# A change to a kernel

A Trainium2 kernel in raw Bass. Each change is traced through the code before it is run; then its result is given, and at the end why.

## The inputs

The reference program's inputs, by name, type and shape:

~~~text
x: float32 [64, 128, 256]
ctx_1024: float32 [64, 128, 256]
g_xattn: float32 [2]
g_ffn: float32 [2]
L0_ffn_w1: float32 [1024, 256]
L0_ffn_conv_w: float32 [1024, 1, 3]
L0_ffn_conv_b: float32 [1024]
L0_ffn_w2: float32 [256, 1024]
L1_xattn_Wq: float32 [256, 256]
L1_xattn_Wk: float32 [256, 256]
L1_xattn_Wv: float32 [256, 256]
L1_ffn_gate_weight: float32 [8, 256]
L1_ffn_e_score_correction_bias: float32 [8]
L1_ffn_gate_proj: float32 [8, 128, 256]
L1_ffn_up_proj: float32 [8, 128, 256]
L1_ffn_down_proj: float32 [8, 256, 128]
~~~

## The kernel

This version passes the check below. Parts that the changes do not touch are left out, as marked.

~~~python
from contextlib import ExitStack
import concourse.bass as bass
from concourse import mybir
F32 = mybir.dt.float32
F16 = mybir.dt.float16
ALU = mybir.AluOpType
ACT = mybir.ActivationFunctionType
AX = mybir.AxisListType
P = 128
TILES = 64
D = 256
DC = D // P
HEADS = 16
DH = D // HEADS
SLOT = 4 * DH
VW = 2 * DH
HG = 4
NG = HEADS // HG
PAIRS = HEADS // 2
UNROLL = 8
HID = 1024
HC = HID // P
GT = 4
GROUPS = TILES // GT
GW = GT * P
EXPERTS = 8
EGROUPS = 4
TOP = 2
WS = 32.0
# ... lines 30 to 32 left out
def reach(engine, semaphore, value):
    if isinstance(value, int) and value <= 0:
        return
    engine.wait_ge(semaphore, value)
def run_steps(engine, step, period, head, count, tail, first=0):
    for i in range(first, head):
        step(i, i % period)
    with engine.Fori(head // period, count // period) as j:
        for u in range(period):
            step(j * period + u, u)
    for i in range(count, count + tail):
        step(i, i % period)
def head_of(g, k):
    return 8 * (g // 2) + 2 * k + g % 2, g % 2
def inside(t, count):
    return not isinstance(t, int) or 0 <= t < count
# ... lines 49 to 52 left out
def start_stage(nc, io, m, sem, fill_constants, make_spread):
# ... lines 54 to 57 left out
    steps = deviation_signals(sem, "first")
    x_view = io["x"].rearrange("b s d -> s b d")
    ctx_view = io["ctx_1024"].rearrange("b s d -> s b d")
    with nc.Block() as block:
        @block.sync
        def _(sp):
            def load_x(c):
                a, b = X_CUTS[c:c + 2]
                sp.dma_start(m.x[:, a:b, :], x_view[:, a:b, :]).then_inc(x_in[c], 16)
            def load_ctx(c):
                a, b = CTX_CUTS[c:c + 2]
                sp.dma_start(m.ctx[:, a:b, :], ctx_view[:, a:b, :]).then_inc(m.ctx_in[c], 16)
# ... lines 70 to 76 left out
        def _(act):
            act.dma_start(m.gates[:, 0:2], io["g_xattn"].rearrange("(a n) -> a n", a=1).broadcast_to([P, 2])).then_inc(gates_in, 16)
            act.dma_start(m.gates[:, 2:4], io["g_ffn"].rearrange("(a n) -> a n", a=1).broadcast_to([P, 2])).then_inc(gates_in, 16)
# ... lines 80 to 84 left out
        def _(pool):
            nc.gpsimd.memset(m.ident32[:, :], 1.0).then_inc(const_made, 1)
            pool.wait_ge(const_made, 1)
            nc.gpsimd.affine_select(out=m.ident32[:, :], in_=m.ident32[:, :], pattern=[[-1, P]], compare_op=ALU.is_equal,
                                    fill=0.0, base=0, channel_multiplier=1).then_inc(const_made, 1)
            pool.wait_ge(const_made, 2)
            nc.gpsimd.tensor_copy(m.ident16[:, :], m.ident32[:, :]).then_inc(const_made, 1)
# ... lines 92 to 95 left out
        def _(dve):
# ... lines 97 to 104 left out
def deviation_signals(sem, name):
    steps = Shared()
    steps.joined, steps.biased, steps.rooted, steps.inverted = (sem(f"{name}_{n}") for n in ("joined", "biased", "rooted", "inverted"))
    return steps
def deviation_chain(nc, dve, m, steps):
    even_mean, even_dev, odd_mean, odd_dev = (m.stats[:, :, k] for k in (1, 2, 4, 5))
    nc.vector.tensor_tensor(m.mean2[:, :], even_mean, odd_mean, ALU.add).then_inc(steps.joined, 1)
    nc.vector.tensor_tensor(m.root[:, :], even_mean, odd_mean, ALU.subtract).then_inc(steps.joined, 1)
# ... lines 113 to 127 left out
def deviation_stage(nc, m, sem, name, start_loads=None):
    steps = deviation_signals(sem, name)
    with nc.Block() as block:
        if start_loads is not None:
            @block.sync
            def _(sp):
                start_loads(sp)
        @block.vector
        def _(dve):
            deviation_chain(nc, dve, m, steps)
        @block.scalar
        def _(act):
            deviation_root(nc, act, m, steps)
def projection_weights(nc, io, m, w_hi, w_lo, psum, make_spread, sem):
    with ExitStack() as ctx:
# ... lines 143 to 145 left out
        loaded, hi_ok, lo_ok, turned, copied = (sem(f"proj_{n}") for n in ("loaded", "hi_ok", "lo_ok", "turned", "copied"))
        def start_loads(sp):
            for n, name in enumerate(("L1_xattn_Wq", "L1_xattn_Wk", "L1_xattn_Wv")):
                sp.dma_start(raw[:, n, :, :], io[name].rearrange("(c p) d -> p c d", p=P)).then_inc(loaded, 16)
        deviation_stage(nc, m, sem, "deviation", start_loads)
        block = ctx.enter_context(nc.Block())
        @block.vector
        def _(dve):
            dve.wait_ge(loaded, 48)
            dve.wait_ge(hi_ok, 1)
            nc.vector.scalar_tensor_tensor(out=lo[:], in0=raw[:], scalar=WS, in1=hi[:], op0=ALU.mult, op1=ALU.subtract).then_inc(lo_ok, 1)
# ... lines 157 to 162 left out
        def _(act):
            act.wait_ge(loaded, 48)
            nc.scalar.activation(hi[:], raw[:], ACT.Copy, scale=WS).then_inc(hi_ok, 1)
        @block.gpsimd
        def _(pool):
            make_spread(pool)
        @block.tensor
        def _(pe):
            for n in range(4):
                pe.wait_ge((hi_ok, lo_ok)[n // 2], 1)
# ... lines 173 to 178 left out
def recycle(nc, held):
    nc.clear_and_free_semaphores(held)
    with nc.Block() as block:
        @block.sync
        def _(sp):
            sp.nop()
def attention_stage(nc, io, m, layer, sem_scope):
    L = layer
    scale = WS if layer else 1.0
    TL, SL, EL, VL = (n + L for n in (1, 2, 3, 4))
    FL, last_lag = VL + 1, VL + 2
    head = UNROLL * (-(-last_lag // UNROLL))
    with ExitStack() as ctx:
        held = []
        ctx.callback(recycle, nc, held)
        def sem(name):
            held.append(nc.alloc_semaphore(f"a{layer}_{name}"))
            return held[-1]
        def sb(name, shape, dt):
            return ctx.enter_context(nc.sbuf_tensor(f"a{layer}_{name}", shape, dt))
        def bank(name, dt=F32):
            return ctx.enter_context(nc.psum_tensor(f"a{layer}_{name}", [P, 2048 // (4 if dt == F32 else 2)], dt))
        def banks(name):
            return ctx.enter_context(nc.psum_tensor(f"a{layer}_{name}", [P, 2 * HG * P], F32))
# ... lines 203 to 208 left out
        spread_made = sem("spread_made")
        def make_spread(pool):
            nc.gpsimd.memset(spread[:], scale * scale).then_inc(spread_made, 1)
            pool.wait_ge(spread_made, 1)
            nc.gpsimd.affine_select(out=spread[:], in_=spread[:], pattern=[[-1, PAIRS], [0, P]],
                                    compare_op=ALU.is_equal, fill=0.0, base=0, channel_multiplier=1).then_inc(spread_made, 1)
            pool.wait_ge(spread_made, 2)
            nc.gpsimd.affine_select(out=spread[:], in_=spread[:], pattern=[[-1, PAIRS], [0, P]],
                                    compare_op=ALU.not_equal, fill=scale * scale, base=-SLOT, channel_multiplier=1).then_inc(spread_made, 1)
            pool.wait_ge(spread_made, 3)
        if layer:
            w_hi, w_lo = sb("w_hi", [P, DC, 3 * D], F16), sb("w_lo", [P, DC, 3 * D], F16)
            halves = [score[:, n * HG * P:(n + 1) * HG * P].bitcast(F16) for n in range(2)]
            projection_weights(nc, io, m, w_hi, w_lo, halves, make_spread, sem)
# ... lines 223 to 241 left out
        gate = sb("gate", [P, 1], F32)
# ... lines 243 to 247 left out
        made, nf_ok, qh_ok, ql_ok, kh_ok, kl_ok = (sem(n) for n in ("made", "nf_ok", "qh_ok", "ql_ok", "kh_ok", "kl_ok"))
        q_turn, k_turn, m_turn = sem("q_turn"), sem("k_turn"), sem("m_turn")
        q_copied, k_copied, m_copied = sem("q_copied"), sem("k_copied"), sem("m_copied")
        scores_ok, max_ok, neg_ok = sem("scores_ok"), sem("max_ok"), sem("neg_ok")
        scores_t_ok, exp_ok, v_ok = sem("scores_t_ok"), sem("exp_ok"), sem("v_ok")
        values_ok, evicted, out_ok, rsum_ok, out_read, fin_ok = (sem(n) for n in (
            "values_ok", "evicted", "out_ok", "rsum_ok", "out_read", "fin_ok"))
        if layer:
            nh_ok, nl_ok, ch_ok, cl_ok = sem("nh_ok"), sem("nl_ok"), sem("ch_ok"), sem("cl_ok")
            s_turn, s_copied, q_proj, kv_proj = sem("s_turn"), sem("s_copied"), sem("q_proj"), sem("kv_proj")
        def fill_constants(dve, tanh_made=None):
# ... lines 259 to 267 left out
            nc.vector.tensor_scalar(gate[:], m.tanh_gates[:, layer:layer + 1], 1.0 / scale, None, ALU.mult).then_inc(made, 1)
            dve.wait_ge(made, 7)
            if layer:
                nc.vector.scalar_tensor_tensor(out=shift[:], in0=m.mean, scalar=-1.0, in1=m.rstd, op0=ALU.mult, op1=ALU.mult).then_inc(made, 1)
                nc.vector.tensor_scalar(sign[:], gate[:], 0.0, 2.0, ALU.is_ge, ALU.mult).then_inc(made, 1)
                dve.wait_ge(made, 9)
                nc.vector.tensor_scalar(sign[:], sign[:], 1.0, None, ALU.subtract).then_inc(made, 1)
                dve.wait_ge(made, 10)
                nc.vector.tensor_tensor(gate[:], gate[:], sign[:], ALU.mult).then_inc(made, 1)
                nc.vector.tensor_scalar(v_pad[:, :, :, DH:DH + 1], v_pad[:, :, :, DH:DH + 1], sign[:, 0:1], None, ALU.mult).then_inc(made, 1)
                dve.wait_ge(made, 12)
        if layer:
            with nc.Block() as block:
                @block.vector
                def _(dve):
# ... lines 283 to 285 left out
        with nc.Block() as block:
            if layer:
                @block.sync
                def _(sp):
                    sp.wait_ge(cl_ok, 3 * EXPERTS)
# ... lines 291 to 297 left out
            def _(pe):
                def turn_maxima(t, u):
                    reach(pe, neg_ok, t + 1)
                    nc.tensor.transpose(neg_turned, neg_max[:, u % 2, :, :].rearrange("p r n -> p (r n)"),
                                        m.ident16[:, :]).then_inc(m_turn, 1)
                def do_scores(t, u, p):
# ... lines 304 to 307 left out
                    for k in range(HG):
                        for half in range(2):
                            h, _ = head_of(2 * p + half, k)
# ... lines 311 to 314 left out
                def do_scores_t(t, u, p):
# ... lines 316 to 318 left out
                    for k in range(HG):
                        for half in range(2):
                            h, _ = head_of(2 * p + half, k)
# ... lines 322 to 324 left out
                        for half in range(2):
                            h, _ = head_of(2 * p + half, k)
# ... lines 327 to 330 left out
                def do_values(t, u):
# ... lines 332 to 337 left out
                    for g in range(NG):
                        for k in range(HG):
                            h, _ = head_of(g, k)
# ... lines 341 to 343 left out
                def turn_out(t):
# ... lines 345 to 349 left out
                    last.then_inc(out_ok, 1)
# ... lines 351 to 378 left out
                def step(i, u):
# ... lines 380 to 427 left out
            def _(dve):
# ... lines 429 to 442 left out
                def step(i, u):
# ... lines 444 to 459 left out
                    if layer and inside(i - 2, TILES):
                        reach(dve, v_ok, i - 1)
                        nc.vector.scalar_tensor_tensor(out=k_stack[:, (u - 2) % 2, :, 1, :], in0=heads(kv_ps[:, 0:D]), scalar=0.0,
                                                       in1=k_stack[:, (u - 2) % 2, :, 0, :], op0=ALU.max, op1=ALU.subtract).then_inc(kl_ok, 1)
                    if not layer and run_front:
                        reach(dve, qh_ok, i - 1)
                        reach(dve, ql_ok, i - 1)
                        nc.vector.tensor_scalar(normed[:, u % 2, :], m.x[:, i, :], m.mean[:, bass.ds(i, 1)], m.rstd[:, bass.ds(i, 1)],
                                                ALU.subtract, ALU.mult).then_inc(nf_ok, 1)
# ... lines 469 to 476 left out
                    if run_project:
                        reach(dve, qh_ok, i)
                        nc.vector.scalar_tensor_tensor(out=q_stack[:, (u - 1) % 2, :, 2, :], in0=heads(q_ps[:, 0:D]), scalar=0.0,
                                                       in1=q_stack[:, (u - 1) % 2, :, 0, :], op0=ALU.max, op1=ALU.subtract).then_inc(ql_ok, 1)
# ... lines 481 to 488 left out
            def _(act):
                nc.scalar.preload_act_table(ACT.Exp)
                def do_exp(t, u, p):
# ... lines 492 to 494 left out
                    nc.scalar.activation(exp32[:, u % 2, 2 * p:2 * p + 2, :], score_t[:, :].rearrange("p (g n) -> p g n", g=2), ACT.Exp,
                                         scale=DH ** -0.5 / (scale * scale)).then_inc(exp_ok, 1)
                def step(i, u):
# ... lines 498 to 504 left out
                    if inside(i, TILES):
                        if layer:
# ... lines 507 to 510 left out
                            nc.scalar.activation(split[:, u % 2, 1, :], m.ctx[:, i, :], ACT.Copy).then_inc(ch_ok, 1)
                        else:
                            reach(act, k_turn, i - 1)
                            nc.scalar.activation(k_stack[:, u % KR, :, 0:3:2, :], twice(m.ctx[:, i, :]), ACT.Copy).then_inc(kh_ok, 1)
# ... lines 515 to 538 left out
                    if layer and inside(i - 1, TILES):
                        nc.scalar.activation(v_pad[:, (u - 1) % VR, :, 0:DH], heads(kv_ps[:, D:2 * D]), ACT.Relu,
                                             scale=gate[:, 0:1]).then_inc(v_ok, 1)
                run_steps(act, step, UNROLL, head, TILES, last_lag)
            @block.gpsimd
            def _(pool):
                def step(i, u):
                    if inside(i, TILES):
                        if layer:
                            reach(pool, ch_ok, i + 1)
                            nc.gpsimd.tensor_tensor(split[:, u % 2, 3, :], m.ctx[:, i, :], split[:, u % 2, 1, :],
                                                    ALU.subtract).then_inc(cl_ok, 1)
                        else:
                            reach(pool, kh_ok, i + 1)
                            nc.gpsimd.tensor_tensor(k_stack[:, u % KR, :, 1, :], heads(m.ctx[:, i, :]), k_stack[:, u % KR, :, 0, :],
                                                    ALU.subtract).then_inc(kl_ok, 1)
                            nc.gpsimd.tensor_tensor(v_pad[:, u % VR, :, 0:DH], heads(m.ctx[:, i, :]),
                                                    gate[:, 0:1, None].broadcast_to([P, HEADS, DH]), ALU.mult).then_inc(v_ok, 1)
                            reach(pool, qh_ok, i + 1)
                            nc.gpsimd.tensor_tensor(q_stack[:, u % 2, :, 2, :], heads(normed[:, u % 2, :]), q_stack[:, u % 2, :, 0, :],
                                                    ALU.subtract).then_inc(ql_ok, 1)
                    if layer and inside(i, TILES):
# ... lines 561 to 564 left out
                        nc.gpsimd.tensor_tensor(split[:, u % 2, 2, :], normed[:, u % 2, :], split[:, u % 2, 0, :],
                                                ALU.subtract).then_inc(nl_ok, 1)
                    if inside(i - FL, TILES):
                        t = i - FL
                        reach(pool, out_read, t + 1)
                        nc.gpsimd.tensor_tensor(m.x[:, t, :], m.x[:, t, :], mixed[:, (u - FL) % 2, :], ALU.add).then_inc(fin_ok, 1)
                run_steps(pool, step, UNROLL, head, TILES, last_lag)
def bitnet_stage(nc, io, m):
    lag, head = 4, 4
    with ExitStack() as ctx:
        def sem(name):
            return ctx.enter_context(nc.semaphore(f"b_{name}"))
        def sb(name, shape, dt=F32):
            return ctx.enter_context(nc.sbuf_tensor(f"b_{name}", shape, dt))
        def bank(name, dt=F32):
            return ctx.enter_context(nc.psum_tensor(f"b_{name}", [P, 2048 // (4 if dt == F32 else 2)], dt))
# ... lines 581 to 593 left out
        with ExitStack() as prep:
# ... lines 595 to 600 left out
            w_in, taps_in, rows_ok, total_ok, chain, turned, copied, w1_in = (sem(n) for n in (
                "w_in", "taps_in", "rows_ok", "total_ok", "chain", "turned", "copied", "w1_in"))
            def start_loads(sp):
                sp.dma_start(raw[0][:].rearrange("p (c d) -> p c d", c=HC), io["L0_ffn_w1"].rearrange("(c p) d -> p c d", p=P)).then_inc(w1_in, 16)
                sp.dma_start(raw[1][:].rearrange("p (c d) -> p c d", c=DC), io["L0_ffn_w2"].rearrange("(c p) d -> p c d", p=P)).then_inc(w_in, 16)
                with nc.allow_non_contiguous_dma(reason="small"):
                    sp.dma_start(taps[:], io["L0_ffn_conv_w"].rearrange("(c p) a k -> p c (a k)", p=P)).then_inc(taps_in, 16)
                    sp.dma_start(conv_b[:], io["L0_ffn_conv_b"].rearrange("(c p) -> p c", p=P)).then_inc(taps_in, 16)
            deviation_stage(nc, m, sem, "deviation", start_loads)
            block = prep.enter_context(nc.Block())
            @block.tensor
            def _(pe):
                pe.wait_ge(rows_ok, 2)
                nc.tensor.matmul(spread_ps[:, 0:2], m.ones32[:, 0:1].broadcast_to([P, P]), rows[:, :], start=True, stop=True).then_inc(total_ok, 1)
                pe.wait_ge(chain, 13)
# ... lines 616 to 625 left out
            def _(dve):
                step = [0]
                def then(instruction):
                    step[0] += 1
                    instruction.then_inc(chain, 1)
                    dve.wait_ge(chain, step[0])
                dve.wait_ge(w1_in, 16)
                nc.vector.tensor_reduce(rows[:, 0:1], raw[0][:], AX.X, ALU.add, apply_absolute_value=True).then_inc(rows_ok, 1)
                dve.wait_ge(w_in, 16)
# ... lines 635 to 666 left out
        (cent_ok, in_ok, scaled_ok, xint_ok, hi_ok, lo_ok, t_turn, t_copied, hid_ok, tap_r, tap_l, conv_ok, hidden_ok,
         peak_turn, peak_ok, mid_ok, spread_ok, scales_ok, mult_ok, ints_ok, half_ok, fin_ok) = (sem(n) for n in (
# ... lines 669 to 674 left out
        with nc.Block() as block:
            @block.tensor
            def _(pe):
# ... lines 678 to 702 left out
                def step(j, u):
# ... lines 704 to 720 left out
                    if inside(j, GROUPS):
# ... lines 722 to 725 left out
                        for d in range(DC):
# ... lines 727 to 731 left out
                            last.then_inc(t_turn, 1)
                run_steps(pe, step, 2, head, GROUPS, lag)
            @block.vector
            def _(dve):
# ... lines 736 to 740 left out
                def round_hidden(t, u, n):
# ... lines 742 to 744 left out
                    nc.vector.scalar_tensor_tensor(out=ints[:, n, :], in0=hidden[:, u % 2, n, :], scalar=MAGIC,
                                                   in1=magic[:, 0:1].broadcast_to([P, GW]), op0=ALU.add, op1=ALU.subtract).then_inc(ints_ok, 1)
# ... lines 747 to 776 left out
                def step(j, u):
                    for c in range(HC):
# ... lines 779 to 788 left out
                        if c == 2 and inside(j, GROUPS):
                            reach(dve, scaled_ok, j + 1)
                            nc.vector.tensor_scalar(centred[:], centred[:], MAGIC, MAGIC, ALU.add, ALU.subtract).then_inc(xint_ok, 1)
                        if c == 2 and inside(j - 4, GROUPS):
# ... lines 793 to 798 left out
                            last.then_inc(fin_ok, 1)
                        if c == 3 and inside(j - 2, GROUPS):
                            token_scales(j - 2, u)
                        if c == 4 and inside(j, GROUPS):
# ... lines 803 to 806 left out
                            last.then_inc(lo_ok, 1)
# ... lines 808 to 813 left out
            def _(act):
# ... lines 815 to 818 left out
                def step(j, u):
                    for c in range(HC):
# ... lines 821 to 825 left out
                        if inside(j - 1, GROUPS):
# ... lines 827 to 834 left out
                            nc.scalar.activation(shifted[:, c % 2, :], src[:, :], ACT.Copy, scale=taps[:, c, 0:1]).then_inc(tap_l, 1)
# ... lines 836 to 843 left out
                        if c == 3 and inside(j, GROUPS):
# ... lines 845 to 848 left out
                            last.then_inc(hi_ok, 1)
# ... lines 850 to 852 left out
                        if c in (6, 7) and inside(j, GROUPS):
                            d = c - 6
                            reach(act, t_turn, 2 * j + (d + 1))
                            nc.scalar.activation(x_turned[:, d, :, :, :], turn[0][:, :].rearrange("p (a t k) -> p a t k", a=2, t=GT),
                                                 ACT.Copy).then_inc(t_copied, 1)
                run_steps(act, step, 2, head, GROUPS, lag)
            @block.gpsimd
            def _(pool):
                def step(j, u):
# ... lines 862 to 875 left out
                run_steps(pool, step, 2, head, GROUPS, lag)
def load_experts(nc, sp, io, m):
    with nc.allow_non_contiguous_dma(reason="small"):
        for c in range(DC):
            sp.dma_start(m.router_raw[:, c, :], io["L1_ffn_gate_weight"][:, c * P:(c + 1) * P].rearrange("e p -> p e")).then_inc(m.expert_loaded[3], 16)
    sp.dma_start(m.router_bias[:], io["L1_ffn_e_score_correction_bias"].rearrange("(a n) -> a n", a=1).broadcast_to([P, EXPERTS])).then_inc(m.expert_loaded[3], 16)
    for n, name in enumerate(("L1_ffn_gate_proj", "L1_ffn_up_proj")):
        sp.dma_start(m.expert_raw[n], io[name].rearrange("e i d -> i e d")).then_inc(m.expert_loaded[n], 16)
    down = io["L1_ffn_down_proj"].rearrange("e (c p) i -> c p e i", p=P)
    for c in range(DC):
        sp.dma_start(m.expert_raw[2][:, :, c * P:(c + 1) * P], down[c]).then_inc(m.expert_loaded[2], 16)
    for n, count in enumerate((16, 16, 32, 48)):
        sp.wait_ge(m.expert_loaded[n], count)
def expert_stage(nc, io, m):
    lag, head = 2, 2
    with ExitStack() as ctx:
        def sem(name):
            return ctx.enter_context(nc.semaphore(f"e_{name}"))
        def sb(name, shape, dt=F32):
            return ctx.enter_context(nc.sbuf_tensor(f"e_{name}", shape, dt))
# ... lines 896 to 908 stand in the diff
        raw, raw_r, loaded = m.expert_raw, m.router_raw, m.expert_loaded
        spare = m.ctx[:, 3 * EXPERTS:6 * EXPERTS, :].bitcast(F16).rearrange("p (h n t) d -> p h n (t d)", h=2, n=3)
        hi, lo = ([spare[:, part, n, :].rearrange("p (e d) -> p e d", e=EXPERTS) for n in range(3)] for part in range(2))
        turn_lo = [bank[:, :].bitcast(F16) for bank in out]
        hi_made, lo_made, hi_turned, lo_turned, hi_copied, lo_copied, const_ok, route_ok = (sem(n) for n in (
            "hi_made", "lo_made", "hi_turned", "lo_turned", "hi_copied", "lo_copied", "const_ok", "route_ok"))
        def turned_to(n, part, c):
            if n < 2:
                return wt[("gate", "up")[n]][:, part, c, :], lambda ap: ap
            return down_t[:, part, :, c * P:(c + 1) * P], lambda ap: ap.rearrange("p (e k) -> p e k", k=P)
        normed = sb("normed", [P, GT, D])
        n_parts = sb("n_parts", [P, 2, GT, D], F16)
        n_turned = sb("n_turned", [P, 2, DC, 2, GT, P], F16)
        score = sb("score", [P, GT, EXPERTS])
        choice = sb("choice", [P, GT, EXPERTS])
        group = sb("group", [P, GT, EGROUPS])
        above4, equal4 = sb("above4", [P, GT, EGROUPS, EGROUPS]), sb("equal4", [P, GT, EGROUPS, EGROUPS])
        above8, equal8 = sb("above8", [P, GT, EXPERTS, EXPERTS]), sb("equal8", [P, GT, EXPERTS, EXPERTS])
# ... lines 927 to 954 stand in the diff
                terms = ((0, 0), (0, 1), (1, 0))
                def product(dst, w, u, e):
                    for n, (part, wpart) in enumerate(terms):
                        for d in range(DC):
                            last = nc.tensor.matmul(dst[:, :], w[:, wpart, d, e * P:(e + 1) * P],
                                                    n_turned[:, u % 2, d, part, :, :].rearrange("p t k -> p (t k)"),
                                                    start=(n == 0 and d == 0), stop=(n == 2 and d == DC - 1))
                    return last
                def down(t, e):
                    n = t * EXPERTS + e
                    reach(pe, alo_ok, n + 1)
                    if e == 0:
                        reach(pe, fin_ok, t)
# ... lines 968 to 973 left out
                    last.then_inc(down_ok, 1)
                    return last
                def turn_tokens(j):
                    reach(pe, lo_ok, j + 1)
                    for d in range(DC):
                        reach(pe, t_copied, 2 * j + (d - 1))
                        for part in range(2):
                            for k in range(GT):
                                n = part * GT + k
                                last = nc.tensor.transpose(turn[d][:, n * P:(n + 1) * P], n_parts[:, part, k, d * P:(d + 1) * P], m.ident16[:, :])
                        last.then_inc(t_turn, 1)
                def logits(j, u):
                    reach(pe, t_copied, 2 * j + 2)
                    reach(pe, w_copied, j)
                    for k in range(GT):
                        for s, (part, wpart) in enumerate(((0, 0), (0, 1), (1, 0), (1, 1))):
                            for d in range(DC):
                                last = nc.tensor.matmul(route_ps[:, k * EXPERTS:(k + 1) * EXPERTS], n_turned[:, u % 2, d, part, k, :],
                                                        router[:, wpart, d, :], start=(s == 0 and d == 0), stop=(s == 3 and d == DC - 1))
                    last.then_inc(logits_ok, 1)
# ... lines 994 to 1001 stand in the diff
                    for c in range(DC):
                        reach(pe, hi_copied, 2 * n + c - 1)
                        if n == 1:
                            reach(pe, t_copied, c + 1)
                        for e in range(EXPERTS):
                            last = nc.tensor.transpose(turn[c][:, e * P:(e + 1) * P], hi[n][:, e, c * P:(c + 1) * P], m.ident16[:, :])
                        last.then_inc(hi_turned, 1)
                def turn_low(n):
                    pe.wait_ge(lo_made, n + 1)
                    for c in range(DC):
                        reach(pe, lo_copied, 2 * n + c - 1)
                        for e in range(EXPERTS):
                            last = nc.tensor.transpose(turn_lo[c][:, e * P:(e + 1) * P], lo[n][:, e, c * P:(c + 1) * P], m.ident16[:, :])
# ... lines 1015 to 1018 left out
                turn_tokens(0)
                turn_hi(1)
                pe.wait_ge(route_ok, 3)
                logits(0, 0)
                turn_low(1)
                turn_hi(2)
                turn_low(2)
# ... lines 1026 to 1052 stand in the diff
                        if e >= 1 and inside(j - 1, GROUPS):
                            down(j - 1, e - 1)
# ... lines 1055 to 1074 stand in the diff
                        step[0] += 1
                        instruction.then_inc(chain, 1)
                        reach(dve, chain, j * CH + step[0])
                    def ranks(values, count, above, equal, before, rank):
                        theirs = values[:, :, None, :].broadcast_to([P, GT, count, count])
                        own = values[:, :, :, None].broadcast_to([P, GT, count, count])
                        first = before[:, None, :, :].broadcast_to([P, GT, count, count])
                        then(nc.vector.tensor_tensor(above[:], theirs, own, ALU.is_gt))
                        then(nc.vector.tensor_tensor(equal[:], theirs, own, ALU.is_equal))
                        then(nc.vector.tensor_tensor(equal[:], equal[:], first, ALU.mult))
                        then(nc.vector.tensor_tensor(above[:], above[:], equal[:], ALU.add))
                        then(nc.vector.tensor_reduce(rank[:], above[:], AX.X, ALU.add))
                    if piece == 0:
                        reach(dve, score_ok, j + 1)
                        then(nc.vector.tensor_tensor(choice[:], score[:], bias[:, None, :].broadcast_to([P, GT, EXPERTS]), ALU.add))
                        then(nc.vector.tensor_tensor(group[:], choice[:, :, 0::2], choice[:, :, 1::2], ALU.add))
                        ranks(group, EGROUPS, above4, equal4, before4, rank4)
                        assert step[0] == 7
                    if piece == 1:
                        then(nc.vector.scalar_tensor_tensor(out=choice[:].rearrange("p t (g s) -> p t g s", s=2),
                                                            in0=rank4[:, :, :, None].broadcast_to([P, GT, EGROUPS, 2]), scalar=float(TOP),
                                                            in1=choice[:].rearrange("p t (g s) -> p t g s", s=2), op0=ALU.is_lt, op1=ALU.mult))
                        ranks(choice, EXPERTS, above8, equal8, before8, rank8)
                        assert step[0] == 13
                    if piece == 2:
                        then(nc.vector.scalar_tensor_tensor(out=weight[:], in0=rank8[:], scalar=float(TOP), in1=score[:], op0=ALU.is_lt, op1=ALU.mult))
# ... lines 1101 to 1112 stand in the diff
                        last = nc.vector.tensor_scalar(normed[:, k, :], m.x[:, j * GT + k, :], m.mean[:, j, k:k + 1],
                                                       m.rstd[:, j, k:k + 1], ALU.subtract, ALU.mult)
                    last.then_inc(norm_ok, 1)
                def copy_turned(j, u):
                    for d in range(DC):
                        reach(dve, t_turn, 2 * j + (d + 1))
                        nc.vector.tensor_copy(n_turned[:, u % 2, d, :, :, :],
# ... lines 1120 to 1126 stand in the diff
                                                   op0=ALU.mult, op1=ALU.subtract).then_inc(lo_made, 1)
                def copy_low(n):
                    for c in range(DC):
                        dve.wait_ge(lo_turned, 2 * n + c + 1)
                        dst, blocks = turned_to(n, 1, c)
                        nc.vector.tensor_copy(dst, blocks(turn_lo[c])).then_inc(lo_copied, 1)
                norm(0)
                nc.vector.tensor_copy(router[:, 0, :, :], raw_r[:]).then_inc(route_ok, 1)
                dve.wait_ge(route_ok, 1)
                nc.vector.tensor_tensor(router[:, 1, :, :], raw_r[:], router[:, 0, :, :], ALU.subtract).then_inc(route_ok, 1)
                nc.vector.tensor_scalar(res_gate[:], m.tanh_gates[:, 3:4], 1.0 / WS, None, ALU.mult).then_inc(route_ok, 1)
                dve.wait_ge(route_ok, 3)
                make_low(0)
# ... lines 1140 to 1146 stand in the diff
                        make_low(2)
                        copy_low(1)
                copy_low(2)
                copy_weights(0, 0)
                dve.wait_ge(lo_copied, 3 * DC)
                def step(j, u):
                    if inside(j, GROUPS):
                        norm(j)
                    for e in range(EXPERTS):
                        if inside(j - 1, GROUPS):
                            expert(j - 1, u - 1, e)
                        if e == 0 and inside(j - 2, GROUPS):
                            t = j - 2
                            reach(dve, down_ok, t * EXPERTS + EXPERTS)
                            for k in range(GT):
                                x = m.x[:, t * GT + k, :]
                                last = nc.vector.scalar_tensor_tensor(out=x, in0=out[k // 2][:, (k % 2) * D:(k % 2 + 1) * D],
                                                                      scalar=res_gate[:, 0:1], in1=x, op0=ALU.mult, op1=ALU.add)
# ... lines 1165 to 1173 stand in the diff
            def _(act):
                nc.scalar.preload_act_table(ACT.Sigmoid)
                def split(j):
                    reach(act, norm_ok, j + 1)
                    reach(act, t_turn, 2 * j)
                    nc.scalar.activation(n_parts[:, 0, :, :], normed[:], ACT.Copy).then_inc(hi_ok, 1)
                def probabilities(j):
                    reach(act, logits_ok, j + 1)
                    reach(act, w_ok, j)
                    nc.scalar.activation(score[:].rearrange("p t e -> p (t e)"), route_ps[:, 0:GT * EXPERTS], ACT.Sigmoid).then_inc(score_ok, 1)
                def make_hi(n):
                    nc.scalar.activation(hi[n], raw[n], ACT.Copy, scale=WS).then_inc(hi_made, 1)
# ... lines 1186 to 1198 left out
                act.wait_ge(hi_copied, 3 * DC)
                def step(j, u):
                    if inside(j, GROUPS):
                        split(j)
                    for e in range(EXPERTS):
                        if inside(j - 1, GROUPS):
# ... lines 1205 to 1211 stand in the diff
                            nc.scalar.activation(a_parts[:, e % 2, 0, :], act3[:, e % 2, :], ACT.Copy).then_inc(ahi_ok, 1)
                        if e == 2 and inside(j, GROUPS):
                            probabilities(j)
                run_steps(act, step, 2, head, GROUPS, lag, first=1)
            @block.gpsimd
            def _(pool):
                def split_low(j):
                    reach(pool, hi_ok, j + 1)
# ... lines 1220 to 1238 stand in the diff
                    for e in range(EXPERTS):
                        if inside(j - 1, GROUPS):
                            reach(pool, ahi_ok, (j - 1) * EXPERTS + (e + 1))
                            nc.gpsimd.tensor_tensor(a_parts[:, e % 2, 1, :], act3[:, e % 2, :], a_parts[:, e % 2, 0, :],
                                                    ALU.subtract).then_inc(alo_ok, 1)
                run_steps(pool, step, 2, head, GROUPS, lag, first=1)
def build_program(nc, io):
    with ExitStack() as ctx:
        m = Shared()
        def sb(name, shape, dt=F32):
            return ctx.enter_context(nc.sbuf_tensor(name, shape, dt))
        def sem(name):
            return ctx.enter_context(nc.semaphore(name))
        m.x = sb("x", [P, TILES, D])
        m.gates, m.tanh_gates = sb("gates", [P, 4]), sb("tanh_gates", [P, 4])
        m.ident32, m.ident16 = sb("ident32", [P, P]), sb("ident16", [P, P], F16)
# ... lines 1255 to 1261 left out
        m.ctx = sb("ctx", [P, TILES, D])
        m.expert_raw = [m.ctx[:, n * EXPERTS:(n + 1) * EXPERTS, :] for n in range(3)]
        m.expert_loaded = [sem(f"expert_loaded{n}") for n in range(4)]
        attention_stage(nc, io, m, 0, sem)
# ... lines 1266 to 1268 left out
        attention_stage(nc, io, m, 1, sem)
        deviation_stage(nc, m, sem, "dev3")
# ... lines 1271 to 1290 left out
~~~

## The check

Each version is built for the chip and then run in the instruction-level simulator with its race detector on. The run must end, and the outputs must be finite and agree with the reference within bounds. A version can fail by a data race, a semaphore race, a deadlock, NaN or inf, wrong values, a read of memory that it has not written, or a refusal by the build. The simulator fills memory that was never written with NaN and refuses most reads of bytes that still belong to an earlier tile.

## Change 1, to the kernel above

~~~diff
--- before.py
+++ after.py
@@ -896,13 +896,12 @@
         def bank(name, dt=F32):
             return ctx.enter_context(nc.psum_tensor(f"e_{name}", [P, 2048 // (4 if dt == F32 else 2)], dt))
         turn = [bank("turn0", F16), bank("turn1", F16)]
-        gate_ps, up_ps, weight_ps, route_ps = (bank(n) for n in ("gate_ps", "up_ps", "weight_ps", "route_ps"))
+        gate_ps, up_ps, route_ps = [bank("gate0"), bank("gate1")], bank("up_ps"), bank("route_ps")
         out = [bank("out0"), bank("out1")]
         wt = {name: sb(f"{name}_t", [P, 2, DC, EXPERTS * P], F16) for name in ("gate", "up")}
         down_t = sb("down_t", [P, 2, EXPERTS, D], F16)
         router = sb("router", [P, 2, DC, EXPERTS], F16)
         bias = m.router_bias
-        select = sb("select", [4 * EXPERTS, EXPERTS, P], F16)
         before4 = sb("before4", [P, EGROUPS, EGROUPS])
         before8 = sb("before8", [P, EXPERTS, EXPERTS])
         res_gate = sb("res_gate", [P, 1])
@@ -927,28 +926,40 @@
         rank4, rank8 = sb("rank4", [P, GT, EGROUPS]), sb("rank8", [P, GT, EXPERTS])
         total = sb("total", [P, GT])
         weight = sb("weight", [P, GT, EXPERTS])
-        w_parts = sb("w_parts", [P, GT, 2, EXPERTS], F16)
-        w_turned = sb("w_turned", [4 * EXPERTS, 2, GW], F16)
+        w_rows = sb("w_rows", [EXPERTS, 2, GW])
+        w_all = [m.ctx[:, a:a + 2 * EXPERTS, :].rearrange("p (e s) d -> p e (s d)", e=EXPERTS) for a in (6 * EXPERTS, 3 * EXPERTS)]
+        w_in, w_out = [[sem(f"w_in{u}_{n}") for n in range(EXPERTS // 2)] for u in range(2)], sem("w_out")
+        w_dram = nc.dram_tensor("e_weights", (2, EXPERTS // 2, 2 * GW), F32, kind="Internal").ap()
         sig = sb("sig", [P, 2, GW])
         act1, act2, act3 = sb("act1", [P, 2, GW]), sb("act2", [P, 2, GW]), sb("act3", [P, 2, GW])
         a_parts = sb("a_parts", [P, 2, 2, GW], F16)
-        (norm_ok, hi_ok, lo_ok, t_turn, t_copied, logits_ok, score_ok, chain, w_ok, w_turn, w_copied, gate_ok, up_ok, weight_ok,
-         sig_ok, act1_ok, act2_ok, act3_ok, ahi_ok, alo_ok, down_ok, out_ok, fin_ok, stored, w_zero) = (sem(n) for n in (
+        (norm_ok, hi_ok, lo_ok, t_turn, t_copied, logits_ok, score_ok, chain, w_ok, w_turn, w_copied, gate_ok, up_ok,
+         sig_ok, act1_ok, act2_ok, act3_ok, ahi_ok, alo_ok, down_ok, out_ok, fin_ok, stored) = (sem(n) for n in (
              "norm_ok", "hi_ok", "lo_ok", "t_turn", "t_copied", "logits_ok", "score_ok", "route_chain", "w_ok", "w_turn", "w_copied",
-             "gate_ok", "up_ok", "weight_ok", "sig_ok", "act1_ok", "act2_ok", "act3_ok", "ahi_ok", "alo_ok", "down_ok", "out_ok",
-             "fin_ok", "stored", "w_zero"))
-        CH = 18
+             "gate_ok", "up_ok", "sig_ok", "act1_ok", "act2_ok", "act3_ok", "ahi_ok", "alo_ok", "down_ok", "out_ok",
+             "fin_ok", "stored"))
+        CH = 17
         with nc.Block() as block:
             @block.sync
             def _(sp):
                 view = io["out"].rearrange("b s d -> s b d")
+                def spread_weights(j, u):
+                    reach(sp, w_copied, j + 1)
+                    sp.dma_start(w_dram[u % 2].rearrange("n (a d) -> (n a) d", a=2), w_rows[:, u % 2, :]).then_inc(w_out, 16)
+                    reach(sp, w_out, 16 * (j + 1))
+                    for n in range(EXPERTS // 2):
+                        sp.dma_start(w_all[u % 2][:, 2 * n:2 * n + 2, :].rearrange("p e d -> p (e d)"),
+                                     w_dram[u % 2, n:n + 1, :].broadcast_to([P, 2 * GW])).then_inc(w_in[u % 2][n], 16)
+                spread_weights(0, 0)
                 def step(j, u):
                     if inside(j - 2, GROUPS):
                         t = j - 2
                         reach(sp, fin_ok, t + 1)
                         sp.dma_start(view[:, (t * GT):(t * GT) + GT, :] if isinstance(t, int) else view[:, bass.ds(t * GT, GT), :],
                                      m.x[:, (t * GT):(t * GT) + GT, :] if isinstance(t, int) else m.x[:, bass.ds(t * GT, GT), :]).then_inc(stored, 16)
-                run_steps(sp, step, 2, head, GROUPS, lag)
+                    if inside(j, GROUPS):
+                        spread_weights(j, u)
+                run_steps(sp, step, 2, head, GROUPS, lag, first=1)
                 sp.wait_ge(stored, 16 * GROUPS)
             @block.tensor
             def _(pe):
@@ -994,8 +1005,7 @@
                 def turn_weights(j):
                     reach(pe, w_ok, j + 1)
                     for k in range(GT):
-                        last = nc.tensor.transpose(route_ps[0:2 * EXPERTS, :].bitcast(F16)[:, k * P:(k + 1) * P],
-                                                   w_parts[:, k, :, :].rearrange("p a e -> p (a e)"), m.ident16[:, :])
+                        last = nc.tensor.transpose(route_ps[0:EXPERTS, k * P:(k + 1) * P], weight[:, k, :], m.ident32[:, :])
                     last.then_inc(w_turn, 1)
                 def turn_hi(n):
                     pe.wait_ge(hi_made, n + 1)
@@ -1026,27 +1036,22 @@
                 turn_weights(0)
                 pe.wait_ge(hi_copied, 3 * DC)
                 pe.wait_ge(lo_copied, 3 * DC)
-                pe.wait_ge(const_ok, 7)
                 def step(j, u):
                     for e in range(EXPERTS):
                         if inside(j - 1, GROUPS):
                             n = (j - 1) * EXPERTS + e
                             if e == 0:
                                 reach(pe, t_copied, 2 * j)
-                            reach(pe, act1_ok, n)
-                            product(gate_ps, wt["gate"], u - 1, e).then_inc(gate_ok, 1)
+                            reach(pe, act1_ok, n - 1)
+                            product(gate_ps[e % 2], wt["gate"], u - 1, e).then_inc(gate_ok, 1)
                             reach(pe, act2_ok, n)
                             product(up_ps, wt["up"], u - 1, e).then_inc(up_ok, 1)
-                            if e == 0:
-                                reach(pe, w_copied, j)
-                            reach(pe, act3_ok, n)
-                            nc.tensor.matmul(weight_ps[:, :], select[:, e, :], w_turned[:, (u - 1) % 2, :], start=True, stop=True).then_inc(weight_ok, 1)
                         if inside(j, GROUPS):
                             if e == 1:
                                 turn_tokens(j)
                             if e == 2:
                                 logits(j, u)
-                            if e == 6:
+                            if e == 5:
                                 turn_weights(j)
                         if e == 0 and inside(j - 2, GROUPS):
                             down(j - 2, EXPERTS - 1)
@@ -1055,20 +1060,19 @@
                 run_steps(pe, step, 2, head, GROUPS, lag, first=1)
             @block.vector
             def _(dve):
-                nc.vector.memset(w_turned[:], 0.0).then_inc(w_zero, 1)
-                dve.wait_ge(w_zero, 1)
                 def expert(t, u, e):
                     n = t * EXPERTS + e
                     p = e % 2
                     reach(dve, sig_ok, n + 1)
-                    nc.vector.tensor_tensor(act1[:, p, :], sig[:, p, :], gate_ps[:, :], ALU.mult).then_inc(act1_ok, 1)
+                    nc.vector.tensor_tensor(act1[:, p, :], sig[:, p, :], gate_ps[p][:, :], ALU.mult).then_inc(act1_ok, 1)
                     reach(dve, up_ok, n + 1)
+                    if e % 2 == 0:
+                        reach(dve, w_in[u % 2][e // 2], 8 * t + (8 if u % 2 else 16))
+                    nc.vector.tensor_tensor(act2[:, p, :], w_all[u % 2][:, e, :], up_ps[:, :], ALU.mult).then_inc(act2_ok, 1)
                     reach(dve, act1_ok, n + 1)
-                    nc.vector.tensor_tensor(act2[:, p, :], act1[:, p, :], up_ps[:, :], ALU.mult).then_inc(act2_ok, 1)
-                    reach(dve, weight_ok, n + 1)
                     reach(dve, act2_ok, n + 1)
                     reach(dve, alo_ok, n - 1)
-                    nc.vector.tensor_tensor(act3[:, p, :], act2[:, p, :], weight_ps[:, :], ALU.mult).then_inc(act3_ok, 1)
+                    nc.vector.tensor_tensor(act3[:, p, :], act1[:, p, :], act2[:, p, :], ALU.mult).then_inc(act3_ok, 1)
                 def route(j, piece):
                     step = [(0, 7, 13)[piece]]
                     def then(instruction):
@@ -1101,12 +1105,8 @@
                         then(nc.vector.tensor_reduce(total[:], weight[:], AX.X, ALU.add))
                         then(nc.vector.tensor_scalar(total[:], total[:], 1e-20, None, ALU.add))
                         then(nc.vector.reciprocal(total[:], total[:]))
-                        then(nc.vector.tensor_tensor(weight[:], weight[:], total[:, :, None].broadcast_to([P, GT, EXPERTS]), ALU.mult))
-                        nc.vector.tensor_copy(w_parts[:, :, 0, :], weight[:]).then_inc(w_ok_hi, 1)
-                        reach(dve, w_ok_hi, j + 1)
-                        nc.vector.tensor_tensor(w_parts[:, :, 1, :], weight[:], w_parts[:, :, 0, :], ALU.subtract).then_inc(w_ok, 1)
+                        nc.vector.tensor_tensor(weight[:], weight[:], total[:, :, None].broadcast_to([P, GT, EXPERTS]), ALU.mult).then_inc(w_ok, 1)
                         assert step[0] == CH
-                w_ok_hi = sem("w_ok_hi")
                 def norm(j):
                     reach(dve, lo_ok, j)
                     for k in range(GT):
@@ -1120,7 +1120,7 @@
                                               turn[d][:, :].rearrange("p (a t k) -> p a t k", a=2, t=GT)).then_inc(t_copied, 1)
                 def copy_weights(j, u):
                     reach(dve, w_turn, j + 1)
-                    nc.vector.tensor_copy(w_turned[0:2 * EXPERTS, u % 2, :], route_ps[0:2 * EXPERTS, :].bitcast(F16)[:, 0:GW]).then_inc(w_copied, 1)
+                    nc.vector.tensor_scalar(w_rows[:, u % 2, :], route_ps[0:EXPERTS, :], 1.0 / (WS * WS), None, ALU.mult).then_inc(w_copied, 1)
                 def make_low(n):
                     dve.wait_ge(hi_made, n + 1)
                     nc.vector.scalar_tensor_tensor(out=lo[n], in0=raw[n], scalar=WS, in1=hi[n],
@@ -1140,7 +1140,7 @@
                 copy_turned(0, 0)
                 make_low(1)
                 copy_low(0)
-                dve.wait_ge(const_ok, 5)
+                dve.wait_ge(const_ok, 4)
                 for piece in range(3):
                     route(0, piece)
                     if piece == 0:
@@ -1165,9 +1165,9 @@
                             last.then_inc(fin_ok, 1)
                         if e == 1 and inside(j, GROUPS):
                             copy_turned(j, u)
-                        if e in (3, 4, 5) and inside(j, GROUPS):
-                            route(j, e - 3)
-                        if e == EXPERTS - 1 and inside(j, GROUPS):
+                        if e in (2, 3, 4) and inside(j, GROUPS):
+                            route(j, e - 2)
+                        if e == 5 and inside(j, GROUPS):
                             copy_weights(j, u)
                 run_steps(dve, step, 2, head, GROUPS, lag, first=1)
             @block.scalar
@@ -1205,7 +1205,7 @@
                             n = (j - 1) * EXPERTS + e
                             reach(act, gate_ok, n + 1)
                             reach(act, act1_ok, n - 1)
-                            nc.scalar.activation(sig[:, e % 2, :], gate_ps[:, :], ACT.Sigmoid, scale=1.0 / WS).then_inc(sig_ok, 1)
+                            nc.scalar.activation(sig[:, e % 2, :], gate_ps[e % 2][:, :], ACT.Sigmoid, scale=1.0 / WS).then_inc(sig_ok, 1)
                         if inside(j - 1, GROUPS):
                             reach(act, act3_ok, n + 1)
                             reach(act, down_ok, n - 1)
@@ -1220,19 +1220,12 @@
                     nc.gpsimd.tensor_tensor(n_parts[:, 1, :, :], normed[:], n_parts[:, 0, :, :], ALU.subtract).then_inc(lo_ok, 1)
                 nc.gpsimd.memset(before4[:], 1.0).then_inc(const_ok, 1)
                 nc.gpsimd.memset(before8[:], 1.0).then_inc(const_ok, 1)
-                nc.gpsimd.memset(select[:], 1.0 / (WS * WS)).then_inc(const_ok, 1)
-                pool.wait_ge(const_ok, 3)
+                pool.wait_ge(const_ok, 2)
                 nc.gpsimd.affine_select(out=before4[:], in_=before4[:], pattern=[[1, EGROUPS], [-1, EGROUPS]], compare_op=ALU.is_gt,
                                         fill=0.0, base=0, channel_multiplier=0).then_inc(const_ok, 1)
                 nc.gpsimd.affine_select(out=before8[:], in_=before8[:], pattern=[[1, EXPERTS], [-1, EXPERTS]], compare_op=ALU.is_gt,
                                         fill=0.0, base=0, channel_multiplier=0).then_inc(const_ok, 1)
                 split_low(0)
-                nc.gpsimd.affine_select(out=select[:], in_=select[:], pattern=[[-1, EXPERTS], [0, P]], compare_op=ALU.is_equal,
-                                        fill=0.0, base=0, channel_multiplier=1).then_inc(const_ok, 1)
-                pool.wait_ge(const_ok, 6)
-                nc.gpsimd.affine_select(out=select[:], in_=select[:], pattern=[[-1, EXPERTS], [0, P]], compare_op=ALU.not_equal,
-                                        fill=1.0 / (WS * WS), base=-EXPERTS, channel_multiplier=1).then_inc(const_ok, 1)
-                pool.wait_ge(const_ok, 7)
                 def step(j, u):
                     if inside(j, GROUPS):
                         split_low(j)
~~~

### Trace

1. Hunks in order.
 - PSUM: `weight_ps` is removed and `gate_ps` becomes two banks. `select` is removed.
 - `w_parts` and `w_turned` are removed. `w_rows` [8,2,512] F32, `w_all` (views of `m.ctx`), `w_in` (2×4), `w_out` and DRAM `w_dram` (2,4,1024) are added. `CH` goes from 18 to 17.
 - SP gains `spread_weights`, and its loop starts at 1.
 - `turn_weights` transposes F32 `weight` through `ident32`.
 - PE drops the `const_ok` wait, the weight matmul and its waits. `turn_weights` moves to e=5.
 - DVE: `act2` = `w_all`·up and `act3` = `act1`·`act2`. The tail of route is shorter, `copy_weights` writes `w_rows`, `const_ok` drops to 4, and route and copy move earlier.
 - ACT's sigmoid reads `gate_ps[e % 2]`. Pool loses the `select` constants.

2. PSUM and space. The banks are turn0, turn1, gate0, gate1, up, route, out0 and out1: eight of 2 KiB, as before. SBUF per partition loses 2048 + 128 + 2048 bytes and gains 4096, so it shrinks.

3. Shapes.
 - `w_all`: 16 slots of 256 become 8 rows of 512, which equals GW.
 - `w_dram[u % 2]` (4,1024) becomes (8,512), with row e at n=e//2, a=e%2. The read of row n, 1024 wide, lands in experts 2n and 2n+1. The mapping agrees.
 - The DMAs touch only DRAM and SBUF.
 - The transpose takes [128,8] F32 into [8,128] F32. PSUM accepts it, since a transpose keeps the input dtype. Four of them fill columns 0 to 511 of partitions 0 to 7, and `copy_weights` reads exactly those.
 - `ident32` is made in the start stage by memset and `affine_select`, and no printed line rewrites it.

4. Do the `w_all` bytes hold anything live?
 - u=0 is ctx slots 48–63 and u=1 is slots 24–39. `expert_raw` is 0–23 and `spare` is 24–47, so u=0 overlaps neither.
 - u=1 overlaps hi/lo. Its first write is `spread_weights(1, 1)`, behind `reach(sp, w_copied, j + 1)` = 2. That needs DVE's `copy_weights(1)`, which comes after `dve.wait_ge(lo_copied, 3 * DC)` and after `w_turn` 2. PE gives that `w_turn` after `pe.wait_ge(hi_copied, 3 * DC)`.
 - Every transpose of hi and lo is therefore finished, as are the DVE reads that made lo. The overlap is ordered.

5. Semaphore values of `w_in`.
 - Set 0 receives 16 at j=0, 32 at j=2, and so on. The wait `8 * t + (8 if u % 2 else 16)` gives 16 at t=0 and 32 at t=2.
 - Set 1 gives 16 at t=1, 32 at t=3 and 128 at t=15.
 - The loop calls `expert(j - 1, u - 1, e)`. At u=0 that is −1, and −1 % 2 = 1, the odd set, with t odd. Correct.
 - Can two DMAs in flight share one semaphore? The j=2 DMA on set 0 needs `w_copied` 3. DVE reaches that after step 1 waited for all four set-0 semaphores (e=0,2,4,6). So each full 16 arrives before the next begins, which is what the Trainium skill's DMA page asks for.
 - `w_out` is waited at 16(j+1) before the next write is issued.

6. Buffer reuse.
 - `w_rows` slot: `copy_weights(j)` at e=5 follows waits on `w_in` of group j−1. Those DMAs were issued after `w_out` 16j, so the DMA reads for j−1 and j−2 have ended.
 - `w_dram` slot: the write at j follows `w_copied` j+1, and DVE had already waited for all reads of j−2. The read-after-write is closed by `reach(sp, w_out, 16 * (j + 1))`.
 - `w_all` slot: the `act2` reads of group j−2 ended in step j−1, where DVE waited `act2_ok`. Nothing is left open here.

7. Gate banks.
 - PE writes expert n to bank n%2 after `act1_ok` ≥ n−1, so `act1` of n−2 has read that bank. `sig` of n−2 had read it earlier through `sig_ok`.
 - Expert n−1 may still be read, but in the other bank, so no bank collision arises. EXPERTS is even, so e parity and n parity agree across groups.
 - `up_ps` keeps `reach(pe, act2_ok, n)`, and `act2` is still its only reader.

8. DVE arithmetic and reuse.
 - `act2` takes one PSUM input and `act3` none, so the limit of one PSUM tensor input holds.
 - `act3` waits for both `act1_ok` and `act2_ok` n+1.
 - May `act2[p]` of n overwrite what `act3` of n−2 is still reading? DVE has waited `sig_ok` n+1. ACT's `sig` of n follows its wait `act3_ok` n for the previous expert, so `act3` of n−1 is complete.
 - Scale: sig·gate carries WS, up carries WS, and `w_rows` carries 1/WS². This equals the old `select` value.

9. Route count. Pieces end at 7 and 13. Piece 2 has select 14, sum 15, add 16 and reciprocal 17, then the multiply signals `w_ok`. The assert against 17 holds. The next rewrite of `weight` follows `copy_weights`, which waits `w_turn`, so PE's reads have ended and the unchained multiply has completed.

10. `const_ok` receives two memsets and two selects: 4. Pool waits 2 and DVE waits 4, so the selects are complete before use. PE's old wait covered only `select`.

11. Do the earlier positions deadlock? Take a middle step j.
 - DVE's route piece 0, after expert 2, needs `score_ok`. ACT's `probabilities` at e=2 needs `act3` of 2 (done), the down product of expert 0 (issued in PE's trip e=1) and `logits`. PE issues `logits` in trip 2 before `down` of 1, and it needs `copy_turned` from DVE's e=1. No cycle.
 - Piece 2 follows expert 4. That expert's `act3` needs `alo_ok` for expert 2 only.
 - PE in trip 5 issues both products, then waits `w_ok`. DVE gives it before expert 5. `copy_weights` then waits `w_turn`, which PE gives without DVE.
 - SP at step j waits `fin_ok` j−1 (DVE's e=0), then `w_copied` j+1 (e=5), in the order DVE gives them.
 - The last groups are 64/4 = 16, so j=15 is the last spread, and tail steps skip it.

12. `route_ps` reuse. `logits(j)` waits `w_copied` j, so the previous evacuation is done. `turn_weights(j)` waits `w_ok`, which follows the sigmoid's read. The removed e=0 wait on `w_copied` in PE guarded the old `w_turned`; `logits` keeps its own.

13. Weighing. The hidden lines (ACT prologue, part of `down`) are not shown in the change. The riskiest new access is the u=1 spread into the bytes of hi/lo. It is closed by `reach(sp, w_copied, j + 1)` behind the `lo_copied` and `hi_copied` waits. No fault was found, so a pass is the forecast.

Verdict before the run: it passes the check (chance of passing: 87 in 100).

### Result

The version passed the check. It also gave the right result on a Trainium2 chip.

## Why change 1 passed

A near version failed with a semaphore race:

~~~text
SemaphoreRace: SP (I-9776) increments semaphore 172:e_w_in6 from 16 to 32 and is not ordered after DVE (I-11322)'s wait for it >= 16, which can be met by SP (I-9765) (incremented it to 16) and also by this update: on hardware the wait may pass after either.
~~~

From that version to this one:

~~~diff
--- before.py
+++ after.py
@@ -929,6 +929,6 @@
         w_rows = sb("w_rows", [EXPERTS, 2, GW])
         w_all = [m.ctx[:, a:a + 2 * EXPERTS, :].rearrange("p (e s) d -> p e (s d)", e=EXPERTS) for a in (6 * EXPERTS, 3 * EXPERTS)]
-        w_in, w_out = [sem(f"w_in{e}") for e in range(EXPERTS)], sem("w_out")
-        w_dram = nc.dram_tensor("e_weights", (2, EXPERTS, GW), F32, kind="Internal").ap()
+        w_in, w_out = [[sem(f"w_in{u}_{n}") for n in range(EXPERTS // 2)] for u in range(2)], sem("w_out")
+        w_dram = nc.dram_tensor("e_weights", (2, EXPERTS // 2, 2 * GW), F32, kind="Internal").ap()
         sig = sb("sig", [P, 2, GW])
         act1, act2, act3 = sb("act1", [P, 2, GW]), sb("act2", [P, 2, GW]), sb("act3", [P, 2, GW])
@@ -946,9 +946,9 @@
                 def spread_weights(j, u):
                     reach(sp, w_copied, j + 1)
-                    reach(sp, act2_ok, (j - 1) * EXPERTS)
-                    sp.dma_start(w_dram[u % 2], w_rows[:, u % 2, :]).then_inc(w_out, 16)
+                    sp.dma_start(w_dram[u % 2].rearrange("n (a d) -> (n a) d", a=2), w_rows[:, u % 2, :]).then_inc(w_out, 16)
                     reach(sp, w_out, 16 * (j + 1))
-                    for e in range(EXPERTS):
-                        sp.dma_start(w_all[u % 2][:, e, :], w_dram[u % 2, e:e + 1, :].broadcast_to([P, GW])).then_inc(w_in[e], 16)
+                    for n in range(EXPERTS // 2):
+                        sp.dma_start(w_all[u % 2][:, 2 * n:2 * n + 2, :].rearrange("p e d -> p (e d)"),
+                                     w_dram[u % 2, n:n + 1, :].broadcast_to([P, 2 * GW])).then_inc(w_in[u % 2][n], 16)
                 spread_weights(0, 0)
                 def step(j, u):
@@ -1067,5 +1067,6 @@
                     nc.vector.tensor_tensor(act1[:, p, :], sig[:, p, :], gate_ps[p][:, :], ALU.mult).then_inc(act1_ok, 1)
                     reach(dve, up_ok, n + 1)
-                    reach(dve, w_in[e], 16 * (t + 1))
+                    if e % 2 == 0:
+                        reach(dve, w_in[u % 2][e // 2], 8 * t + (8 if u % 2 else 16))
                     nc.vector.tensor_tensor(act2[:, p, :], w_all[u % 2][:, e, :], up_ps[:, :], ALU.mult).then_inc(act2_ok, 1)
                     reach(dve, act1_ok, n + 1)
~~~

The place most likely to break was the reuse of a `w_in` semaphore by a later DMA. In the near version `w_in[e]` served every group.

SP's `spread_weights(1, 1)` needs only `reach(sp, w_copied, j + 1)`, which is 2. DVE signals that in `copy_weights` at `e == 5`, after `expert(0, …, 5)` but before experts 6 and 7. The extra `reach(sp, act2_ok, (j - 1) * EXPERTS)` asks for 0 at j=1 and returns without waiting. So the group 1 DMA could raise `e_w_in6` from 16 to 32 before DVE's wait for 16 at expert 6. The message names exactly that semaphore and those values. By the same order `w_in[7]` is exposed, which the message does not name.

The passing version makes the sets alternate: `[[sem(f"w_in{u}_{n}") ...] for u in range(2)]`. Set 0 is next incremented at j=2, behind `w_copied` 3. DVE gives that in step 2, after step 1 met the group 0 waits at e=0, 2, 4 and 6. `8 * t + (8 if u % 2 else 16)` then matches 16, 32, … per set.

The deciding rule is in the message: an increment that a wait did not count must be ordered after that wait, or after the increments that the wait counted; the group 1 increment of `e_w_in6` was ordered after neither. The Trainium skill's DMA page adds one semaphore per in-flight slot. The near version on a chip: not run.

The trace in hindsight. The forecast was right. Step 5 decided it: it asked whether two DMAs in flight share one semaphore, and closed this with `w_copied` 3 following all four set-0 waits. The recount agrees: set 1 reaches 8 × 16 = 128 at t=15, the value waited for. Steps 4 and 6 closed the reuse of `w_all`, `w_dram` and `w_rows` by printed lines. Step 13 ranked the u=1 spread into the hi/lo bytes as riskiest, while the near run broke on the semaphores that step 5 had closed. Step 13 left the ACT prologue and part of `down` open; the pass shows no failure from them in the check, and the chip result was right too.

To carry over. When double-buffered DMA loads signal completion by semaphore, find the wait that releases the next load and check that the release follows either the consumer's wait on the same semaphore for the previous load or that load's own completion increments, for the last consumers of a group as well as the first. A release given mid-group, as at `e == 5`, leaves the later ones open unless it also follows the completion of their loads or each buffer has its own semaphores.
